# A change to a kernel

A Trainium2 kernel in raw Bass. Each change is traced through the code before it is run; then its result is given, and at the end why.

## The inputs

From the reference program:

~~~python
kernel_name = 'mk_perceiver_d1_seqx_r2_a6c956'
~~~

The reference program's inputs, by name, type and shape:

~~~text
x: float32 [8, 64, 512]
ctx_1024: float32 [8, 1601, 512]
L0_xattn_Wq: float32 [512, 512]
L0_xattn_bq: float32 [512]
L0_xattn_Wk: float32 [512, 512]
L0_xattn_bk: float32 [512]
L0_xattn_Wv: float32 [512, 512]
L0_xattn_bv: float32 [512]
L0_xattn_ln_gamma: float32 [512]
L0_xattn_ln_beta: float32 [512]
L0_attn_q_weight: float32 [512, 16, 32]
L0_attn_v_weight: float32 [512, 16, 32]
L0_attn_out_w: float32 [512, 512]
L0_attn_out_b: float32 [512]
L0_ffn_w_q: float32 [512, 512]
L0_ffn_w_k: float32 [512, 512]
L0_ffn_w_gate: float32 [512, 64]
L0_ffn_value_experts: float32 [8, 8, 512, 64]
L0_ffn_output_experts: float32 [8, 8, 64, 512]
~~~

## The kernel

This version passes the check below. Parts that the changes do not touch are left out, as marked.

~~~python
from contextlib import ExitStack
from math import sqrt
import concourse.bass as bass
from concourse import mybir
F32 = mybir.dt.float32
F32R = mybir.dt.float32r
BF16 = mybir.dt.bfloat16
ALU = mybir.AluOpType
ACT = mybir.ActivationFunctionType
AX_X = mybir.AxisListType.X
P = 128
MASKED = -1e30
LN_EPS = 1e-5
def perceiver_block(nc, a, out):
    B, S, D = a["x"].shape
    T = a["ctx_1024"].shape[1]
    N = B * S
    KC = D // P
    NT = N // P
    ROWS = 4
    CH = T // (P * ROWS)
    REM = T - CH * P * ROWS
    NSLOT = CH * ROWS + 1
    H1 = 16
    D1 = D // H1
    H2 = 8
# ... lines 27 to 37 stand in the diff
        def sem(name):
            return ctx.enter_context(nc.semaphore(name))
        raw = sb("raw", [P, NSLOT, D])
        hi = sb("hi", [P, NSLOT, D], F32R)
        lo = sb("lo", [P, NSLOT, D], F32R)
        xres = sb("xres", [P, NT, D])
        xn = sb("xn", [P, NT, D])
        qT = sb("qT", [P, KC, N])
        g32 = sb("g32", [P, KC, D])
        mb = sb("mb", [P, KC, D])
        wk = sb("wk", [P, KC, D])
        kv = sb("kv", [P, B, D])
        sx = sb("sx", [P, B, D])
        wvh = sb("wvh", [P, KC, D], F32R)
        wvl = sb("wvl", [P, KC, D], F32R)
        gh = sb("gh", [P, KC, D], F32R)
        gl = sb("gl", [P, KC, D], F32R)
        par = sb("par", [P, 3, D])
        psum_tmp = sb("psum_tmp", [P, D])
        bq = sb("bq", [P, KC])
        ident = sb("ident", [P, P])
        identb = sb("identb", [P, P], BF16)
        headmask = sb("headmask", [P, P])
        samepos = sb("samepos", [P, 8])
        apart = sb("apart", [P, 8])
        rowrec = sb("rowrec", [P, KC, 4 * NG])
# ... lines 64 to 69 stand in the diff
        which = sb("which", [P, 32])
        batch_of = sb("batch_of", [P, B])
        ones = sb("ones", [P, 1])
        blank = sb("blank", [P, D], BF16)
# ... lines 74 to 77 left out
        rstd = sb("rstd", [P, NT])
        negmax = sb("negmax", [P, 2, H2])
        rz = sb("rz", [P, 2, H2])
        esum = sb("esum", [P, 2, H2])
# ... lines 82 to 87 stand in the diff
        wv_again = raw[:, 4:8, :]
        wv_raw = sx[:, 4:8, :]
        z = sx[:, 0:4, :]
        tmp = raw[:, 9:11, :]
        wg_raw = raw[:, 8, :].rearrange("p (k n) -> p k n", n=P)
        wg_hi = hi[:, 8, :].rearrange("p (k n) -> p k n", n=P)
        wg_lo = lo[:, 8, :].rearrange("p (k n) -> p k n", n=P)
        sxf = sx[:, :, :].rearrange("p b d -> p (b d)")
        vv = sxf[:, 0:NG * H1 * (D1 + 1)].rearrange("p (g h d) -> p g h d", g=NG, h=H1)
        vals = sxf[:, 0:NT * D].rearrange("p (i h e) -> p i h e", i=NT, h=H2)
        gmT = sxf[0:H2 * NE, 3136:3136 + N]
        oT = xn
        gate_rep = [wk, g32]
        o_buf = [mb, qT]
        gm_rows = nc.dram_tensor("gm_rows", [H2 * NE, N], F32).ap()
        ering = sxf[:, 2112:2112 + 2 * D].rearrange("p (r n) -> p r n", r=2)
        gateT = sxf[:, 3136:3136 + N]
        gsc = raw[:, 11, :].rearrange("p (r n) -> p r n", r=2)
# ... lines 106 to 110 left out
        ps = ctx.enter_context(nc.psum_tensor("ps", [P, 8, 512], F32))
        acc, mir = ps[:, 0:3, :], ps[:, 3:6, :]
        bank = [ps[:, n, :] for n in range(8)]
        ld_x, ld_qv, ld_wq, ld_wv, ld_wk, ld_par, ld_beta = (sem(s) for s in ("ld_x", "ld_qv", "ld_wq", "ld_wv", "ld_wk", "ld_par", "ld_beta"))
        ld_ctx = [sem(f"ld_ctx{c}") for c in range(CH + 1)]
        ld_first, ld_second = sem("ld_first"), sem("ld_second")
        first_hi, first_lo = sem("first_hi"), sem("first_lo")
        ld_bk, ld_bv, ld_wv2, ld_wg = (sem(s) for s in ("ld_bk", "ld_bv", "ld_wv2", "ld_wg"))
        ld_w = [sem("ld_w0"), sem("ld_w1")]
        consts, bfconst, blank_set = sem("consts"), sem("bfconst"), sem("blank_set")
        c_mm, c_done, ld_bq = sem("c_mm"), sem("c_done"), sem("ld_bq")
        s_stats, s_aggr, s_var, s_rstd, s_norm = (
            [sem(f"{s}{n}") for n in range(4)] for s in ("s_stats", "s_aggr", "s_var", "s_rstd", "s_norm"))
        xT_mm, xT_hi, xT_lo = sem("xT_mm"), sem("xT_hi"), sem("xT_lo")
# ... lines 125 to 132 stand in the diff
        bk_near, rk_near, rv_sum, right_near, rb_done, r2_mm, r2_dve, r2_act = (
            sem(s) for s in ("bk_near", "rk_near", "rv_sum", "right_near", "rb_done", "r2_mm", "r2_dve", "r2_act"))
        att_mm, y_done, xb_done, z_done, x1_done, ob_done = (
            sem(s) for s in ("att_mm", "y_done", "xb_done", "z_done", "x1_done", "ob_done"))
        qq_done, vv_mm, vv_done, samepos_done = (sem(s) for s in ("qq_done", "vv_mm", "vv_done", "samepos_done"))
        d_mm, d_add, d_exp, sqb_mm, row_done, d_rec, nv_mm, nv_done, vv_ones = (
            sem(s) for s in ("d_mm", "d_add", "d_exp", "sqb_mm", "row_done", "d_rec", "nv_mm", "nv_done", "vv_ones"))
        lg_mm, mx_done, nm_done, e_done, eT_mm, eT_done = (
            sem(s) for s in ("lg_mm", "mx_done", "nm_done", "e_done", "eT_mm", "eT_done"))
        pT_mm, pT_hi, pT_lo, op_mm, x2_done = (sem(s) for s in ("pT_mm", "pT_hi", "pT_lo", "op_mm", "x2_done"))
        k_done, wg_hi_done, wg_lo_done, gl_mm, gT_done, gl2_mm, ge_done, g_step, gm_done = (
            sem(s) for s in ("k_done", "wg_hi_done", "wg_lo_done", "gl_mm", "gT_done", "gl2_mm", "ge_done", "g_step", "gm_done"))
        gmT_mm, gmT_done, gm_stored = (sem(s) for s in ("gmT_mm", "gmT_done", "gm_stored"))
        ld_rep = [sem("ld_rep0"), sem("ld_rep1")]
        v_zero, v_mm, v_gated, v_added = (sem(s) for s in ("v_zero", "v_mm", "v_gated", "v_added"))
        e_rec, e_scaled, num_mm, oT_done = (sem(s) for s in ("e_rec", "e_scaled", "num_mm", "oT_done"))
        o_mul, o_hi, o_lo, out_mm, fin, st_out = (sem(s) for s in ("o_mul", "o_hi", "o_lo", "out_mm", "fin", "st_out"))
        block = ctx.enter_context(nc.Block())
# ... lines 151 to 154 left out
        def half(h):
            return slice(4 * h, 4 * h + 4)
        def parts(e):
            return NT * (e + 1) if e < 2 else 2 * NT + e - 1
        def of_tile(i):
            return slice(i * P, (i + 1) * P)
        def by_batch(t):
            return t.rearrange("p k (b q) -> p k b q", q=S)
        def vq_bank():
            return bank[7][:, 2 * P:3 * P]
        def num_tile(i):
# ... lines 166 to 172 stand in the diff
            return t[:, 15 * P:16 * P]
        def lower(t):
            return t[:, P:16 * P].rearrange("p (m n) -> p m n", m=3)[:, :, 2 * P:4 * P]
# ... lines 176 to 193 left out
        def spread_heads(t):
            return t[:, 0:P].rearrange("p (c d) -> p c d", d=D1).unsqueeze(2).broadcast_to([P, KC, 4, D1])
        near_heads = headmask[:, :].rearrange("p (j d) -> p j d", d=D1).unsqueeze(1).broadcast_to([P, KC, 4, D1])
# ... lines 197 to 203 left out
        def near4(rows):
            return hm4[rows, :].unsqueeze(1).unsqueeze(3).broadcast_to([rows.stop - rows.start, KC, 4, D1])
        def pair(n):
            return slice(2 * P * n, 2 * P * n + 2 * P)
# ... lines 208 to 224 left out
        def three(pe, dst, wh, wl, xh, xl, first, last):
            pe.matmul(dst, wh, xh, start=first, stop=False)
            pe.matmul(dst, wh, xl, start=False, stop=False)
            return pe.matmul(dst, wl, xh, start=False, stop=last)
# ... lines 229 to 240 stand in the diff
            load_ctx(0, 1)
# ... lines 242 to 247 stand in the diff
            def next_ctx(b, c):
                sp.wait_ge(ctx_sum, b * NADD + (SUMMED[c] - NADD))
                load_ctx(b, c)
            next_ctx(1, 0)
            next_ctx(1, 1)
            sp.dma_start(wk[:, :, :], blocks(a["WkT"])).then_inc(ld_wk, 16)
# ... lines 254 to 262 stand in the diff
            sp.dma_start(left[0:64, :], a["bk"].rearrange("(o d) -> o d", o=1).broadcast_to([64, D])).then_inc(ld_bk, 16)
            sp.dma_start(right, a["bv"].rearrange("(o d) -> o d", o=1).broadcast_to([P, D])).then_inc(ld_bv, 16)
            sp.dma_start(raw[:, half(0), :], blocks(a["qw"])).then_inc(ld_w[0], 16)
            sp.wait_ge(mir_mm, B)
            sp.wait_ge(g_add, 5 * B)
            for t, name in ((gamma, "gamma"), (out_b, "out_b")):
                sp.dma_start(t, a[name].rearrange("(o d) -> o d", o=1).broadcast_to([P, D])).then_inc(ld_par, 16)
# ... lines 270 to 272 left out
            sp.dma_start(raw[:, half(1), :], blocks(a["owT"])).then_inc(ld_w[1], 16)
            sp.wait_ge(gl_done, 3 * B)
            sp.dma_start(g32[:, :, :], blocks(a["vw"])).then_inc(ld_qv, 16)
            sp.wait_ge(w_lo, 3)
            sp.dma_start(raw[:, half(0), :], blocks(a["wq2"])).then_inc(ld_w[0], 16)
# ... lines 278 to 281 left out
            sp.dma_start(raw[:, half(1), :], blocks(a["wk2"])).then_inc(ld_w[1], 16)
            def load_expert(name, e, before):
                sp.wait_ge(w_lo, before)
                sp.dma_start(raw[:, half(e % 2), :], blocks(a[name][e])).then_inc(ld_w[e % 2], 16)
            def load_gates(e):
                rows = gm_rows.rearrange("(k hh e) n -> hh e k n", hh=2, e=NE)
# ... lines 288 to 311 left out
        def _(pool):
            pool.memset(ident[:, :], 0.0).then_inc(consts, 1)
            pool.memset(identb[:, :], 0.0).then_inc(consts, 1)
            pool.memset(headmask[:, :], 1.0).then_inc(consts, 1)
            pool.memset(causal[:, :], 0.0).then_inc(consts, 1)
            pool.memset(ones[:, :], 1.0).then_inc(consts, 1)
# ... lines 318 to 320 left out
            pool.memset(expo[:, :], -0.5).then_inc(consts, 1)
            pool.memset(neghalf[:, :], -0.5).then_inc(consts, 1)
            tie4 = tie[:, :].rearrange("p (g e) -> p g e", e=NE)
            for e in range(NE):
                pool.memset(tie4[:, :, e], float(NE - e)).then_inc(consts, 1)
            pool.wait_ge(consts, 7 + NE)
            for m in (ident, identb):
                pool.affine_select(out=m[:, :], in_=m[:, :], compare_op=ALU.not_equal, fill=1.0, base=0,
                                   pattern=[[-1, P]], channel_multiplier=1).then_inc(consts, 1)
            hm = headmask[:, :].rearrange("p (h d) -> p h d", d=D1)
            pool.affine_select(out=hm, in_=hm, compare_op=ALU.is_ge, fill=0.0, base=0,
                               pattern=[[-D1, 4], [0, D1]], channel_multiplier=1).then_inc(consts, 1)
            pool.wait_ge(consts, 10 + NE)
            pool.affine_select(out=hm, in_=hm, compare_op=ALU.is_ge, fill=0.0, base=D1 - 1,
                               pattern=[[D1, 4], [0, D1]], channel_multiplier=-1).then_inc(consts, 1)
            def rstd_of(n, i):
                pool.wait_ge(s_var[n], i + 1)
                pool.tensor_tensor(rstd[:, i:i + 1], vareps[:, i:i + 1], expo[:, 0:1], ALU.pow).then_inc(s_rstd[n], 1)
# ... lines 339 to 351 stand in the diff
                        pool.wait_ge(sum_out, b)
                    if t in SUMMED:
                        pool.wait_ge(ctx_lo, b * 4 + c + 1)
                    pool.tensor_tensor(psum_tmp[0:k, :], (raw[:, 0, :] if t == 1 else psum_tmp[0:k, :]), raw[0:k, t, :],
                                       ALU.add).then_inc(ctx_sum, 1)
                    n += 1
            def masks():
                cz = causal[:, :].rearrange("p (r j) -> p r j", j=S)
                for n, (fill, base, step) in enumerate(((MASKED, -S, -1), (0.0, -S, 0), (MASKED, 0, -1))):
# ... lines 361 to 372 left out
            pool.wait_ge(sum_out, B)
            for i in range(NT):
                pool.tensor_tensor(xres[:, i, :], xres[:, i, :], beta[:, :], ALU.add).then_inc(xb_done, 1)
# ... lines 376 to 378 left out
            def add_out_b(i):
# ... lines 380 to 382 left out
                pool.tensor_tensor(xres[:, i, :], xres[:, i, :], out_b[:, :], ALU.add).then_inc(ob_done, 1)
# ... lines 384 to 396 left out
            def add_values(e):
                for i in range(NT):
                    pool.wait_ge(v_gated, e * NT + i + 1)
                    v = vals[:, i, :, :]
                    pool.tensor_tensor(v, v, tmp[:, i % 2, :].rearrange("p (h k) -> p h k", k=D2), ALU.add).then_inc(v_added, 1)
            with pool.Fori(0, NE) as e:
                add_values(e)
        @block.scalar
        def _(act):
            def xT_high(n, ks=range(KC)):
                for k in ks:
# ... lines 408 to 418 stand in the diff
                else:
                    act.wait_ge(ld_ctx[c], 16)
                r = ROWS * c + t
                act.activation(hi[:, r, :], raw[:, r, :], ACT.Copy).then_inc(first_hi if t < ROWS - 1 else ctx_hi, 1)
            def cross_rows(b):
# ... lines 424 to 441 stand in the diff
                act.wait_ge(g_add, b * 5 + 5)
                act.wait_ge(gt_mm, b + 1)
                act.activation(lower(ghf), mir[:, 0:2, :].rearrange("p m n -> p (m n)")[:, 0:6 * P].rearrange("p (m n) -> p m n", m=3),
                               ACT.Copy).then_inc(gh_done, 1)
                act.activation(upper(ghf, 5 * P), upper(g32f, 5 * P), ACT.Copy).then_inc(gh_done, 1)
                act.activation(last_block(ghf), last_block(g32f), ACT.Copy).then_inc(gh_done, 1)
            def m_copy(b, ms=range(KC)):
                for m in ms:
                    act.wait_ge(m_mm, b * 4 + m + 1)
                    act.activation(mb[:, m, :], bank[6 + m % 2][:, :], ACT.Copy).then_inc(m_done, 1)
            for c in range(3):
                for t in range(ROWS):
                    first_high(c, t)
            ctx_high(0, 3, True)
            act.wait_ge(ld_wq, 16)
            act.activation(wvh[:, :, :], mb[:, :, :], ACT.Copy).then_inc(w_hi, 1)
# ... lines 458 to 465 stand in the diff
            act.activation(lower(g32f), mir[:, 0:2, :].rearrange("p m n -> p (m n)")[:, 0:6 * P].rearrange("p (m n) -> p m n", m=3),
                           ACT.Copy).then_inc(gh_done, 1)
            ctx_high(1, 1, False)
            act.wait_ge(ld_wv, 16)
            act.wait_ge(q_mm, KC)
            act.activation(wvh[:, :, :], wv_raw, ACT.Copy).then_inc(w_hi, 1)
            act.wait_ge(gh_done, 1)
            act.wait_ge(g_add, 5)
            act.activation(gh[:, :, :], g32[:, :, :], ACT.Copy).then_inc(gh_done, 2)
# ... lines 475 to 512 left out
            def group_spread(n):
                act.wait_ge(r2_mm, n + 1)
                src = group_bank(n).rearrange("p (m d) -> p m d", d=D1)
                dst = kv[:, groups[n][0]:groups[n][1], :].rearrange("p b (c j d) -> p (b c) j d", j=4, d=D1)
# ... lines 517 to 546 left out
            def values_out(g):
                act.wait_ge(vv_mm, g + 1)
                act.activation(vv[:, g, :, 0:D1], vv_bank(g)[:, :].rearrange("p (h d) -> p h d", d=D1), ACT.Copy,
                               scale=INV1).then_inc(vv_done, 1)
# ... lines 551 to 617 left out
        def _(pe):
            def value_query_products():
                pe.wait_ge(ld_qv, 32)
                for c in range(KC):
                    for k in range(KC):
                        for j in range(4):
                            cols = slice(c * P + D1 * j, c * P + D1 * j + D1)
                            mm = pe.matmul(head_block(vq_bank(), c, j), wv_raw[:, k, cols], g32[:, k, cols], start=(k == 0), stop=(k == KC - 1),
                                           skip_group_check=True)
# ... lines 627 to 636 left out
            def first_transposes(part):
                if part == 0:
                    pe.wait_ge(consts, 11 + NE)
                else:
                    pe.wait_ge(xT_lo, 2)
                for k in (2 * part, 2 * part + 1):
                    for i in range(NT):
                        pe.wait_ge(s_norm[0], i + 1)
                        mm = pe.transpose(bank[xT_bank(0, k)][:, i * P:(i + 1) * P], xn[:, i, k * P:(k + 1) * P], ident[:, :])
                    mm.then_inc(xT_mm, 1)
            def first_queries(cs):
                for c in cs:
# ... lines 649 to 652 left out
                    for k in range(KC):
# ... lines 654 to 657 left out
                        cols = slice(c * P, (c + 1) * P)
                        mm = three(pe, bank[6 + c % 2][:, :], wvh[:, k, cols], wvl[:, k, cols], gh[:, k, :], gl[:, k, :],
                                   k == 0, k == KC - 1)
                    mm.then_inc(q_mm, 1)
# ... lines 662 to 668 stand in the diff
                        if first and c < CH:
                            if t == 0:
                                pe.wait_ge(first_hi, 1)
                            elif t < r.stop - 1:
                                pe.wait_ge(first_lo, (ROWS - 1) * c + t - r.start + 1)
                            else:
                                pe.wait_ge(ctx_lo, c + 1)
                        start, stop = t == 0, t == NSLOT - 1
                        if between and t == 2:
                            between()
                        if first and t >= NSLOT - 3 and t != NSLOT - 2:
                            first_transposes((t - NSLOT + 3) // 2)
# ... lines 681 to 708 stand in the diff
                            pe.wait_ge(gh_done, 1)
# ... lines 710 to 723 stand in the diff
                for m, row in enumerate(((blk(c01, 0), blk(c01, 2), blk(c2, 0)),
                                         (blk(c01, 3), blk(c2, 1), blk(c3, 1)),
                                         (blk(c2, 2), blk(c3, 2), blk(c01, 1), blk(c3, 3)))):
                    for n, src in enumerate(row):
                        mm = pe.transpose(mir[:, m, n * P:(n + 1) * P], src, ident[:, :])
                mm.then_inc(mir_mm, 1)
            def g_transposes(b):
                pe.wait_ge(g_add, b * 5 + 5)
                for n, (row, col) in enumerate(((3, 0), (0, 1), (0, 2), (1, 2), (1, 3), (2, 3))):
                    mm = pe.transpose(mir[:, n // 4, (n % 4) * P:(n % 4 + 1) * P], g32[:, row, col * P:(col + 1) * P], ident[:, :])
                mm.then_inc(gt_mm, 1)
            def m_part(b, m, first):
                if first and m == 0:
# ... lines 737 to 739 left out
                if m == 0:
                    pe.wait_ge(gl_done, b * 3 + 3)
                if not first and m == 0:
                    pe.wait_ge(kv_done, b)
                if not (first and m < 2):
                    pe.wait_ge(m_done, b * 4 + m - 1)
                for k in range(KC):
                    rows = slice(m * P, (m + 1) * P)
                    mm = three(pe, bank[6 + m % 2][:, :], gh[:, k, rows], gl[:, k, rows], wvh[:, k, :], wvl[:, k, :],
                               k == 0, k == KC - 1)
                mm.then_inc(m_mm, 1)
            def kv_part(b, cs=range(KC)):
                if cs.start == 0:
                    pe.wait_ge(m_done, b * 4 + 4)
                for c in cs:
                    for k in range(KC):
                        for j in range(4):
                            cols = slice(c * P + D1 * j, c * P + D1 * j + D1)
# ... lines 758 to 761 left out
            def last_kv_part():
                b = B - 1
                for k in range(KC):
# ... lines 765 to 767 left out
                    for c in range(KC):
                        for j in range(4):
                            cols = slice(c * P + D1 * j, c * P + D1 * j + D1)
                            pe.matmul(head_block(bank[6], c, j), wk[:, k, cols], mb[:, k, cols],
                                      start=(k == 0 and c == 0), stop=False, skip_group_check=True)
                for c in range(KC):
                    for j in range(4):
                        cols = slice(c * P + D1 * j, c * P + D1 * j + D1)
# ... lines 776 to 804 left out
            def row_sums():
                pe.wait_ge(half_ones, 2)
                pe.wait_ge(sum_out, B)
                pe.wait_ge(m_done, 4 * (B - 2))
                for odd in range(2):
                    for j in range(4):
                        mm = pe.matmul(bank[7][32 * j:32 * j + 32, :], halves[:, 16 - 16 * odd:48 - 16 * odd], sx[:, 2 * j + odd, :],
                                       start=(odd == 0), stop=(odd == 1))
                mm.then_inc(s_mm, 1)
            def turn_sums():
                pe.wait_ge(srow_done, 1)
                for k in range(KC):
# ... lines 817 to 823 stand in the diff
                    for n in range(2):
                        k = 2 * n + step
                        pe.matmul(bank[0][64 + 32 * n:96 + 32 * n, :], scol[:, k, :], wk[:, k, :], start=(step == 0), stop=(step == 1))
                        mm = pe.matmul(bank[0][32 * n:32 * n + 32, :], scol[:, k, :], wv_again[:, k, :], start=(step == 0), stop=(step == 1))
                mm.then_inc(r_mm, 1)
            def group_corrections(n):
                first, end = groups[n]
# ... lines 831 to 833 left out
                if n == 2:
                    pe.wait_ge(gl_done, 3 * B)
                pe.wait_ge(kv_done, end)
                pe.matmul(group_bank(n), ident[:, :], kv[:, first:end, 0:P], start=True, stop=False, skip_group_check=True)
                pe.wait_ge(rb_done, end)
                at = group_bank(n).rearrange("p (b m) -> p b m", m=P)
                for c in range(KC):
                    for j in range(4):
                        cols = slice(c * P + D1 * j, c * P + D1 * j + D1)
                        mm = pe.matmul(at[D1 * j:D1 * j + D1, :, D1 * c:D1 * c + D1], left[:, cols], raw[:, 4 + first:4 + end, cols],
                                       start=False, stop=True, skip_group_check=True)
                mm.then_inc(r2_mm, 1)
            def attend(i):
# ... lines 847 to 858 left out
                for c in range(KC):
                    for b in (2 * i, 2 * i + 1):
                        cols = slice(c * P, (c + 1) * P)
# ... lines 862 to 898 left out
            def project_1(n, cs):
                for c in cs:
                    if n == 0:
                        pe.wait_ge(y_done, (3, 2, 0, 4)[c])
                    for k in range(KC):
                        if c == 0:
                            pe.wait_ge(xT_lo, KC + KC * n + k + 1)
                        cols = slice(c * P, (c + 1) * P)
# ... lines 907 to 927 left out
            def distances(p):
# ... lines 929 to 931 left out
                for cg in range(2):
                    for j in range(4):
                        row = slice(D1 * j, D1 * j + D1)
                        other = xn[row, 2 * p:2 * p + 2, :].rearrange("p c (g s n) -> p (c g) s n", s=2, n=S)[:, :, cg, :]
                        pe.matmul(ps[S * cg:S * cg + S, near_bank(j), :], neghalf[row, :], other, start=True, stop=False,
                                  skip_group_check=True)
                pe.wait_ge(q_done, KC + 2 * p + 2)
                for c in range(2):
                    for g in range(NG):
                        for cg in range(2):
                            tok = slice(g * P + S * cg, g * P + S * cg + S)
                            for j in range(4):
                                row = slice(D1 * j, D1 * j + D1)
                                dst = ps[S * cg:S * cg + S, near_bank(j), c * 2 * P + g * S:c * 2 * P + g * S + S]
                                mm = pe.matmul(dst, qT[row, 2 * p + c, tok], qT[row, 2 * p + c, tok], start=False, stop=True,
                                               skip_group_check=True)
# ... lines 948 to 1011 left out
            def out_part(i, ks):
                for k in ks:
                    pe.wait_ge(pT_lo, k + 1)
                    rows = slice(i * P, (i + 1) * P)
# ... lines 1016 to 1037 left out
            def queries(c, h):
                if h == 0:
                    pe.wait_ge(x2_done, c + 1)
                for k in range(KC):
                    if c == 0:
                        pe.wait_ge(xT_lo, pair_base(2, h) + k + 1)
                    cols = slice(c * P, (c + 1) * P)
# ... lines 1045 to 1048 left out
            def keys(c):
                for k in range(KC):
                    cols = slice(c * P, (c + 1) * P)
# ... lines 1052 to 1099 left out
            def value_block(e, i):
                if e:
                    pe.wait_ge(v_gated, e * NT + i - 3)
                for k in range(KC):
                    rows = slice(i * P, (i + 1) * P)
# ... lines 1105 to 1136 left out
            def output_products(e):
                pe.wait_ge(w_lo, e + (7 + NE))
                bh, bl = ((wvh, wvl), (gh, gl))[e % 2]
                for i in range(NT):
# ... lines 1141 to 1149 left out
                    for k in range(KC):
                        rows = slice(i * P, (i + 1) * P)
# ... lines 1152 to 1159 left out
        @block.vector
        def _(dve):
            def norm_front(n, i):
                src = xn if n == 1 else xres
                dve.bn_stats(stats[:, i, :], src[:, i, :]).then_inc(s_stats[n], 1)
# ... lines 1165 to 1167 left out
                dve.tensor_scalar(vareps[:, i:i + 1], mv[:, i, 1:2], LN_EPS, None, ALU.add).then_inc(s_var[n], 1)
            def norm_back(n, i):
                src = xn if n == 1 else xres
                dve.wait_ge(s_rstd[n], i + 1)
                dve.tensor_scalar(xn[:, i, :], src[:, i, :], mv[:, i, 0:1], rstd[:, i:i + 1],
                                  ALU.subtract, ALU.mult).then_inc(s_norm[n], 1)
            def xT_low(n, ks=range(KC)):
                for k in ks:
                    dve.wait_ge(xT_hi, KC * (n + n // 2) + k + 1)
                    dve.tensor_tensor(gl[:, k, :], bank[xT_bank(n, k)][:, :], gh[:, k, :].bitcast(F32), ALU.subtract).then_inc(xT_lo, 1)
            def query_copy(k):
# ... lines 1179 to 1202 stand in the diff
                dve.tensor_tensor(g, g, mir[:, :, 0:3 * P], ALU.add).then_inc(g_add, 1)
                g = last_block(g32f)
                dve.tensor_tensor(g, g, mir[:, 2, 3 * P:4 * P], ALU.add).then_inc(g_add, 1)
            def gl_lower(b):
                dve.wait_ge(gh_done, b * 3 + 1)
                dve.tensor_tensor(lower(glf), mir[:, 0:2, :].rearrange("p m n -> p (m n)")[:, 0:6 * P].rearrange("p (m n) -> p m n", m=3),
                                  lower(ghf).bitcast(F32), ALU.subtract).then_inc(gl_done, 1)
            def gl_upper(b):
                dve.wait_ge(g_add, b * 5 + 5)
                dve.wait_ge(gh_done, b * 3 + 3)
                dve.tensor_tensor(upper(glf, 5 * P), upper(g32f, 5 * P), upper(ghf, 5 * P).bitcast(F32), ALU.subtract).then_inc(gl_done, 1)
                dve.tensor_tensor(last_block(glf), last_block(g32f), last_block(ghf).bitcast(F32), ALU.subtract).then_inc(gl_done, 1)
            def kv_keep(b):
                dve.wait_ge(kv_mm, b + 1)
                dve.tensor_copy(kv[:, b, 0:P], bank[6][:, 0:P]).then_inc(kv_done, 1)
            def kv_spread(b):
                dve.wait_ge(kv_mm, b + 1)
# ... lines 1220 to 1226 stand in the diff
                else:
                    dve.wait_ge(ctx_hi, c + 1)
                r = ROWS * c + t
                dve.tensor_tensor(lo[:, r, :], raw[:, r, :], hi[:, r, :].bitcast(F32), ALU.subtract
                                  ).then_inc(first_lo if t < ROWS - 1 else ctx_lo, 1)
            dve.memset(blank[:, :], 0.0).then_inc(blank_set, 1)
            for c in range(2):
                for t in range(ROWS):
# ... lines 1235 to 1245 left out
            xT_low(0, (0, 1))
            def wq_part(ks, done):
                dve.tensor_tensor(wvl[:, ks, :], mb[:, ks, :], wvh[:, ks, :].bitcast(F32), ALU.subtract).then_inc(done, 1)
            dve.wait_ge(w_hi, 1)
# ... lines 1250 to 1264 stand in the diff
            ctx_low(1, 2)
            ctx_low(1, 3)
            dve.wait_ge(gh_done, 3)
            dve.tensor_tensor(gl[:, :, :], g32[:, :, :], gh[:, :, :].bitcast(F32), ALU.subtract).then_inc(gl_done, 3)
            dve.tensor_reduce(samepos[:, :], ident[:, :].rearrange("p (m q) -> p q m", q=8), AX_X, ALU.add).then_inc(samepos_done, 1)
            dve.wait_ge(samepos_done, 1)
            dve.tensor_scalar(apart[:, :], samepos[:, :], 1.0, -MASKED, ALU.subtract, ALU.mult).then_inc(samepos_done, 1)
            dve.tensor_reduce(hm4[:, :], ident[:, :].rearrange("p (n j) -> p j n", j=4), AX_X, ALU.add).then_inc(pick_done, 1)
# ... lines 1273 to 1282 stand in the diff
                ctx_low(b, 1)
# ... lines 1284 to 1293 stand in the diff
            gl_upper(B - 2)
            for c in range(2, 4):
                ctx_low(B - 1, c)
            def w_low(n, slot):
                dve.wait_ge(w_hi, n + 3)
# ... lines 1299 to 1306 stand in the diff
            dve.wait_ge(r_mm, 1)
            dve.wait_ge(ld_bv, 16)
            dve.scalar_tensor_tensor(out=right[top, :], in0=right[top, :], scalar=0.5 * T, in1=bank[0][top, :],
                                     op0=ALU.mult, op1=ALU.add).then_inc(rv_sum, 1)
            dve.tensor_tensor(by_tile(left[low, :]), by_tile(bank[0][low, :]), near4(low), ALU.mult).then_inc(rk_near, 1)
            dve.wait_ge(rv_sum, 1)
            dve.wait_ge(pick_done, 3)
            dve.tensor_tensor(by_tile(right), by_tile(right), near4(slice(0, P)), ALU.mult).then_inc(right_near, 1)
            w_low(W_Q1, 0)
            def group_spread(n):
                dve.wait_ge(r2_mm, n + 1)
                for b in range(groups[n][0], groups[n][1]):
                    m = b - groups[n][0]
                    dve.tensor_tensor(by_head_of(kv[:, b, :]), spread_heads(group_bank(n)[:, m * P:(m + 1) * P]), near_heads,
                                      ALU.mult).then_inc(r2_dve, 1)
            def last_gl_low():
                dve.wait_ge(gh_done, B * 3 - 1)
                dve.tensor_tensor(upper(glf, 5 * P), upper(g32f, 5 * P), upper(ghf, 5 * P).bitcast(F32), ALU.subtract).then_inc(gl_done, 1)
                dve.tensor_tensor(last_block(glf), last_block(g32f), last_block(ghf).bitcast(F32), ALU.subtract).then_inc(gl_done, 1)
                dve.wait_ge(gh_done, B * 3)
                dve.tensor_tensor(lower(glf), mir[:, 0:2, :].rearrange("p m n -> p (m n)")[:, 0:6 * P].rearrange("p (m n) -> p m n", m=3),
                                  lower(ghf).bitcast(F32), ALU.subtract).then_inc(gl_done, 1)
# ... lines 1329 to 1556 left out
def kernel(x, ctx_1024, L0_xattn_Wq, L0_xattn_bq, L0_xattn_Wk, L0_xattn_bk, L0_xattn_Wv, L0_xattn_bv,
# ... lines 1558 to 1562 left out
    D = x.shape[-1]
# ... lines 1564 to 1585 left out
~~~

## The check

Each version is built for the chip and then run in the instruction-level simulator with its race detector on. The run must end, and the outputs must be finite and agree with the reference within bounds. A version can fail by a data race, a semaphore race, a deadlock, NaN or inf, wrong values, a read of memory that it has not written, or a refusal by the build. The simulator fills memory that was never written with NaN and refuses most reads of bytes that still belong to an earlier tile.

## Change 1, to the kernel above

~~~diff
--- before.py
+++ after.py
@@ -27,11 +27,12 @@
     D2 = D // H2
     NE = 8
     NG = S // 16
+    HALF = REM - 1
     INV1 = 1.0 / sqrt(D1)
     SCALE2 = float(D2) ** -0.5
     NADD = NSLOT - 1
     SUMMED = [ROWS * c + ROWS - 1 for c in range(CH)] + [NADD]
-    assert (N, D, KC, NT, CH, NG) == (512, 512, 4, 4, 3, 4) and 0 < REM < P
+    assert (N, D, KC, NT, CH, NG) == (512, 512, 4, 4, 3, 4) and 2 * HALF == P
     with ExitStack() as ctx:
         def sb(name, shape, dt=F32):
             return ctx.enter_context(nc.sbuf_tensor(name, shape, dt))
@@ -64,6 +65,7 @@
         causal = sb("causal", [P, 4 * P], BF16)
         neghalf = sb("neghalf", [P, S])
         cb = sb("cb", [P, KC, P])
+        tail_col = sb("tail_col", [P, KC])
         scol = sb("scol", [P, KC, 4 * B])
         halves = sb("halves", [P, 48])
         hm4 = sb("hm4", [P, 4])
@@ -82,6 +84,7 @@
         erec = sb("erec", [P, 2, H2])
         gamma, beta, out_b = par[:, 0, :], kv[:, B - 1, :], par[:, 2, :]
         cross = par
+        tail_row = cb[:, :, :].rearrange("p k n -> p (k n)")
         g32f, ghf, glf = (t[:, :, :].rearrange("p k n -> p (k n)") for t in (g32, gh, gl))
         left, right, srow = raw[:, 12, :], raw[:, 11, :], raw[:, 10, :]
         row_terms = psum_tmp[:, :].rearrange("p (c j g q) -> p c j g q", c=KC, j=4, q=8)
@@ -125,8 +128,8 @@
         w_hi, w_lo, wq_low = sem("w_hi"), sem("w_lo"), sem("wq_low")
         q_mm, q_done = sem("q_mm"), sem("q_done")
         ctx_hi, ctx_lo, ctx_sum, sum_out = (sem(s) for s in ("ctx_hi", "ctx_lo", "ctx_sum", "sum_out"))
-        gram_mm, cr_act, cr_dve, g_up, mir_mm, g_add, gt_mm, gh_done, gl_done = (
-            sem(s) for s in ("gram_mm", "cr_act", "cr_dve", "g_up", "mir_mm", "g_add", "gt_mm", "gh_done", "gl_done"))
+        gram_mm, cr_act, ld_tail, g_tail, mir_mm, g_add, gt_mm, gh_done, gl_done = (
+            sem(s) for s in ("gram_mm", "cr_act", "ld_tail", "g_tail", "mir_mm", "g_add", "gt_mm", "gh_done", "gl_done"))
         m_mm, m_done, kv_mm, kv_done = (sem(s) for s in ("m_mm", "m_done", "kv_mm", "kv_done"))
         half_ones, s_mm, srow_done, sT_mm, s_done, r_mm, pick_done = (
             sem(s) for s in ("half_ones", "s_mm", "srow_done", "sT_mm", "s_done", "r_mm", "pick_done"))
@@ -166,7 +169,9 @@
             pair_of_banks = ps[:, 2 * (i // 2):2 * (i // 2) + 2, 2 * P * (i % 2):2 * P * (i % 2) + 2 * P]
             return pair_of_banks.rearrange("p b (k q) -> p k b q", q=S)
         def chunk(c):
-            return (slice(ROWS * c, ROWS * c + ROWS), P) if c < CH else (slice(CH * ROWS, CH * ROWS + 1), REM)
+            return slice(ROWS * c, ROWS * c + ROWS) if c < CH else slice(CH * ROWS, CH * ROWS + 1)
+        def landed(c):
+            return 16 if c < CH else 32
         def upper(t, bank_step):
             return t[:, 0:3 * bank_step].rearrange("p (m n) -> p m n", m=3)[:, :, 0:3 * P]
         def last_block(t):
@@ -229,12 +234,21 @@
         @block.sync
         def _(sp):
             def load_ctx(b, c):
-                r, k = chunk(c)
                 if c < CH:
                     src = a["ctx_1024"][b, c * P * ROWS:(c + 1) * P * ROWS, :].rearrange("(p r) d -> p r d", r=ROWS)
+                    sp.dma_start(raw[:, chunk(c), :], src).then_inc(ld_ctx[c], 16)
                 else:
-                    src = a["ctx_1024"][b, CH * P * ROWS:T, :].rearrange("p (r d) -> p r d", r=1)
-                sp.dma_start(raw[0:k, r, :], src).then_inc(ld_ctx[c], 16)
+                    src = a["ctx_1024"][b, CH * P * ROWS:T - 1, :].rearrange("p (r d) -> p r d", r=1)
+                    for rows in (slice(0, HALF), slice(HALF, P)):
+                        sp.dma_start(raw[rows, chunk(c), :], src).then_inc(ld_ctx[c], 16)
+            def load_tail(b):
+                sp.dma_start(tail_row, a["ctx_1024"][b, T - 1:T, :].broadcast_to([P, D])).then_inc(ld_tail, 16)
+                sp.dma_start(tail_col[:, :], a["ctx_1024"][b, T - 1, :].rearrange("(k p) -> p k", p=P),
+                             allow_slow_non_contiguous=True).then_inc(ld_tail, 16)
+            def next_tail(b):
+                sp.wait_ge(sum_out, b)
+                sp.wait_ge(g_add, b * 5 - 4)
+                load_tail(b)
             for t, n, landed in ((0, 1, ld_first), (1, 1, ld_second), (2, 2, ld_ctx[0])):
                 sp.dma_start(raw[:, t:t + n, :], a["ctx_1024"][0, 0:P * ROWS, :].rearrange("(p r) d -> p r d", r=ROWS)[:, t:t + n, :]
                              ).then_inc(landed, 16)
@@ -242,6 +256,7 @@
             sp.dma_start(xres[:, :, :], a["x"].rearrange("b s d -> (b s) d").rearrange("(i p) d -> p i d", p=P)).then_inc(ld_x, 16)
             load_ctx(0, 2)
             load_ctx(0, 3)
+            load_tail(0)
             sp.dma_start(mb[:, :, :], blocks(a["WqT"])).then_inc(ld_wq, 16)
             sp.dma_start(wv_raw, blocks(a["WvT"])).then_inc(ld_wv, 16)
             sp.dma_start(bq[:, :], a["bq"].rearrange("(k p) -> p k", p=P), allow_slow_non_contiguous=True).then_inc(ld_bq, 16)
@@ -254,9 +269,11 @@
             next_ctx(1, 2)
             next_ctx(1, 3)
             sp.dma_start(beta, a["beta"].rearrange("(o d) -> o d", o=1).broadcast_to([P, D])).then_inc(ld_beta, 16)
+            next_tail(1)
             with sp.Fori(2, B) as b:
                 for c in range(CH + 1):
                     next_ctx(b, c)
+                next_tail(b)
             sp.wait_ge(ctx_lo, 4 * B)
             sp.wait_ge(ctx_sum, NADD * B)
             sp.dma_start(wv_again, blocks(a["WvT"])).then_inc(ld_wv2, 16)
@@ -339,13 +356,13 @@
             def sums(b, first):
                 n = 0
                 for t in range(1, NSLOT):
-                    c, k = (t // ROWS, P) if t < CH * ROWS else (CH, REM)
+                    c, k = (t // ROWS, P) if t < CH * ROWS else (CH, HALF)
                     if first and t == 1:
                         pool.wait_ge(ld_first, 16)
                         pool.wait_ge(ld_second, 16)
                         pool.wait_ge(wq_low, 1)
                     elif t % ROWS == 0 or t == (2 if first else 1):
-                        pool.wait_ge(ld_ctx[c], b * 16 + 16)
+                        pool.wait_ge(ld_ctx[c], b * landed(c) + landed(c))
                     if t > 1:
                         pool.wait_ge(ctx_sum, b * NADD + n)
                     elif not first:
@@ -408,11 +425,13 @@
                     act.wait_ge(xT_mm, KC * (n + n // 2) + k + 1)
                     act.activation(gh[:, k, :], bank[xT_bank(n, k)][:, :], ACT.Copy).then_inc(xT_hi, 1)
             def ctx_high(b, c, first):
-                r, k = chunk(c)
-                act.wait_ge(ld_ctx[c], b * 16 + 16)
+                r = chunk(c)
+                act.wait_ge(ld_ctx[c], b * landed(c) + landed(c))
                 if not first:
                     act.wait_ge(gram_mm, b * 4 + c - 3)
-                act.activation(hi[0:k, r, :], raw[0:k, r, :], ACT.Copy).then_inc(ctx_hi, 1)
+                if c == CH:
+                    act.activation(lo[0:HALF, r, :], raw[0:HALF, r, :], ACT.Copy, scale=0.5)
+                act.activation(hi[:, r, :], raw[:, r, :], ACT.Copy).then_inc(ctx_hi, 1)
             def first_high(c, t):
                 if c == 0 and t < 2:
                     act.wait_ge((ld_first, ld_second)[t], 16)
@@ -424,18 +443,11 @@
                 act.wait_ge(gram_mm, b * 4 + 4)
                 act.wait_ge(mir_mm, b)
                 act.wait_ge(g_add, b * 5)
-                for m in range(2):
+                for m in range(3):
                     act.activation(cross[:, m, :], bank[3 + m][:, :], ACT.Copy).then_inc(cr_act, 1)
                 if isinstance(b, int) and b == B - 1:
                     act.wait_ge(s_mm, 1)
                     act.activation(srow, bank[7][:, :], ACT.Copy).then_inc(srow_done, 1)
-                act.wait_ge(gh_done, b * 3)
-                act.wait_ge(gl_done, b * 3)
-                act.wait_ge(gt_mm, b)
-                upper_copy()
-            def upper_copy():
-                act.activation(upper(g32f, 5 * P), acc[:, :, 0:3 * P], ACT.Copy).then_inc(g_up, 1)
-                act.activation(last_block(g32f), acc[:, 2, 3 * P:4 * P], ACT.Copy).then_inc(g_up, 1)
             def gh_high(b):
                 act.wait_ge(m_mm, b * 4)
                 act.wait_ge(gl_done, b * 3)
@@ -458,8 +470,7 @@
             xT_high(0, (0, 1))
             xT_high(0, (2, 3))
             act.wait_ge(gram_mm, 4)
-            upper_copy()
-            for m in range(2):
+            for m in range(3):
                 act.activation(cross[:, m, :], bank[3 + m][:, :], ACT.Copy).then_inc(cr_act, 1)
             ctx_high(1, 0, False)
             act.wait_ge(gt_mm, 1)
@@ -662,7 +673,7 @@
             def gram(b, first, between=None):
                 second = isinstance(b, int) and b == 1
                 for c in range(CH + 1):
-                    r, kk = chunk(c)
+                    r = chunk(c)
                     if not first or c == CH:
                         pe.wait_ge(ctx_lo, b * 4 + c + 1)
                     for t in range(r.start, r.stop):
@@ -681,28 +692,30 @@
                         if start and not first:
                             pe.wait_ge(g_add, b * 5)
                         block = [slice(m * P, (m + 1) * P) for m in range(KC)]
-                        hb = hi[0:kk, t, :].rearrange("p (j n) -> p j n", n=P)
-                        lb = lo[0:kk, t, :].rearrange("p (j n) -> p j n", n=P)
+                        hb = hi[:, t, :].rearrange("p (j n) -> p j n", n=P)
+                        lb = lo[:, t, :].rearrange("p (j n) -> p j n", n=P)
                         high = ((block[0], acc[:, 0, 0:3 * P], hb[:, 0:3, :], True, False), (block[1], acc[:, 1, 0:3 * P], hb[:, 1:4, :], True, False),
                                 (block[2], acc[:, 2, 0:2 * P], hb[:, 2:4, :], True, True), (block[3], acc[:, 2, 2 * P:4 * P], hb[:, 0:4:3, :], False, True))
                         def high_product(m):
                             cols, dst, x, opens, closes = high[m]
-                            pe.matmul(dst, hi[0:kk, t, cols], x, start=start and opens, stop=stop and closes, skip_group_check=True)
+                            if t < CH * ROWS:
+                                pe.matmul(dst, hi[:, t, cols], x, start=start and opens, stop=t == CH * ROWS - 1 and closes,
+                                          skip_group_check=True)
                         if first and start:
                             for m in range(KC):
                                 high_product(m)
                             pe.wait_ge(first_lo, 1)
-                        w = hi[0:kk, t, block[0]]
+                        w = hi[:, t, block[0]]
                         if not (first and start):
                             high_product(0)
                         pe.matmul(acc[:, 0, P:3 * P], w, lb[:, 1:3, :], start=False, stop=stop, skip_group_check=True)
                         pe.matmul(mir[:, 2, 0:2 * P], w, lb[:, 0:4:3, :], start=start, stop=stop, skip_group_check=True)
-                        w = hi[0:kk, t, block[1]]
+                        w = hi[:, t, block[1]]
                         if not (first and start):
                             high_product(1)
                         pe.matmul(acc[:, 1, P:3 * P], w, lb[:, 2:4, :], start=False, stop=stop, skip_group_check=True)
                         pe.matmul(mir[:, 2, 2 * P:4 * P], w, lb[:, 0:2, :], start=False, stop=stop, skip_group_check=True)
-                        w = hi[0:kk, t, block[2]]
+                        w = hi[:, t, block[2]]
                         if not (first and start):
                             high_product(2)
                         if start and second:
@@ -710,14 +723,14 @@
                         elif start and not first:
                             pe.wait_ge(gl_done, b * 3 - 2)
                         pe.matmul(mir[:, 0, :], w, lb, start=start, stop=stop, skip_group_check=True)
-                        w = hi[0:kk, t, block[3]]
+                        w = hi[:, t, block[3]]
                         if not (first and start):
                             high_product(3)
                         mm = pe.matmul(mir[:, 1, :], w, lb, start=start, stop=stop, skip_group_check=True)
                     mm.then_inc(gram_mm, 1)
             def mirror(b):
-                pe.wait_ge(cr_act, b * 2 + 2)
-                pe.wait_ge(cr_dve, b + 1)
+                pe.wait_ge(cr_act, b * 3 + 3)
+                pe.wait_ge(g_add, b * 5 + 3)
                 c2, c3 = cross[:, 0, :], cross[:, 1, :]
                 blk = lambda row, n: row[:, n * P:(n + 1) * P]
                 c01 = cross[:, 2, :]
@@ -817,7 +830,7 @@
                     mm = pe.transpose(bank[7][:, k * P:(k + 1) * P], srow[:, k * P:(k + 1) * P], ident[:, :])
                 mm.then_inc(sT_mm, 1)
             def sum_rows():
-                pe.wait_ge(g_up, 2 * B)
+                pe.wait_ge(g_add, 5 * B - 2)
                 pe.wait_ge(s_done, 1)
                 pe.wait_ge(ld_wv2, 16)
                 for step in range(2):
@@ -1179,24 +1192,33 @@
                 dve.wait_ge(q_mm, k + 1)
                 dve.tensor_scalar(qT[:, k, :], bank[6 + k % 2][:, :], bq[:, k:k + 1], INV1, ALU.add, ALU.mult).then_inc(q_done, 1)
             def ctx_low(b, c):
-                r, k = chunk(c)
+                r = chunk(c)
+                rows = slice(0, P) if c < CH else slice(HALF, P)
                 dve.wait_ge(ctx_hi, b * 4 + c + 1)
-                dve.tensor_tensor(lo[0:k, r, :], raw[0:k, r, :], hi[0:k, r, :].bitcast(F32), ALU.subtract).then_inc(ctx_lo, 1)
-            def cross_copy(b, first):
+                dve.tensor_tensor(lo[rows, r, :], raw[rows, r, :], hi[rows, r, :].bitcast(F32), ALU.subtract).then_inc(ctx_lo, 1)
+            def by_block(t):
+                return t.rearrange("p (m n) -> p m n", n=P)
+            def with_tail(b, first):
                 dve.wait_ge(gram_mm, b * 4 + 4)
+                dve.wait_ge(ld_tail, b * 32 + 32)
                 if not first:
-                    dve.wait_ge(mir_mm, b)
-                dve.tensor_copy(cross[:, 2, :], mir[:, 2, :]).then_inc(cr_dve, 1)
-            def g_sums(b, first):
-                dve.wait_ge(g_up, b * 2 + 2)
-                dve.wait_ge(cr_act, b * 2 + 2)
-                dve.wait_ge(cr_dve, b + 1)
+                    dve.wait_ge(gh_done, b * 3)
+                    dve.wait_ge(gt_mm, b)
+                for m, cols in enumerate((slice(0, 3), slice(1, 4), slice(2, 4), slice(0, 4, 3))):
+                    n = 3 if m < 2 else 2
+                    at = (0, 0, 0, 2)[m]
+                    dve.scalar_tensor_tensor(out=by_block(g32[:, m, :])[:, cols, :], in0=by_block(tail_row)[:, cols, :],
+                                             scalar=tail_col[:, m:m + 1], in1=by_block(acc[:, min(m, 2), :])[:, at:at + n, :],
+                                             op0=ALU.mult, op1=ALU.add).then_inc(g_tail, 1)
+            def straight_sums(b):
+                dve.wait_ge(g_tail, b * 4 + 4)
                 g = g32f[:, 0:10 * P].rearrange("p (m n) -> p m n", m=2)[:, :, 0:P]
-                dve.tensor_tensor(g, g, cross[:, 2, :].rearrange("p (m n) -> p m n", n=P)[:, 0:4:3, :], ALU.add).then_inc(g_add, 1)
+                dve.tensor_tensor(g, g, by_block(mir[:, 2, :])[:, 0:4:3, :], ALU.add).then_inc(g_add, 1)
                 g = g32[:, 2, 2 * P:4 * P]
-                dve.tensor_tensor(g, g, cross[:, 0, 2 * P:4 * P], ALU.add).then_inc(g_add, 1)
-                g = g32[:, 3, :].rearrange("p (m n) -> p m n", n=P)[:, 0:4:3, :]
-                dve.tensor_tensor(g, g, cross[:, 1, :].rearrange("p (m n) -> p m n", n=P)[:, 0:4:3, :], ALU.add).then_inc(g_add, 1)
+                dve.tensor_tensor(g, g, mir[:, 0, 2 * P:4 * P], ALU.add).then_inc(g_add, 1)
+                g = by_block(g32[:, 3, :])[:, 0:4:3, :]
+                dve.tensor_tensor(g, g, by_block(mir[:, 1, :])[:, 0:4:3, :], ALU.add).then_inc(g_add, 1)
+            def turned_sums(b):
                 dve.wait_ge(g_add, b * 5 + 3)
                 dve.wait_ge(mir_mm, b + 1)
                 g = upper(g32f, 5 * P)
@@ -1220,7 +1242,9 @@
                 dve.tensor_tensor(by_head_of(kv[:, b, :]), spread_heads(bank[6]), near_heads, ALU.mult).then_inc(kv_done, 1)
             def sum_copy(b):
                 dve.wait_ge(ctx_sum, b * NADD + NADD)
-                dve.tensor_scalar(sx[:, b, :], psum_tmp[:, :], 1.0, None, ALU.mult).then_inc(sum_out, 1)
+                dve.wait_ge(ld_tail, b * 32 + 32)
+                dve.scalar_tensor_tensor(out=sx[:, b, :], in0=tail_row, scalar=ident[:, 0:1], in1=psum_tmp[:, :],
+                                         op0=ALU.mult, op1=ALU.add).then_inc(sum_out, 1)
             def first_low(c, t):
                 if t < ROWS - 1:
                     dve.wait_ge(first_hi, (ROWS - 1) * c + t + 1)
@@ -1250,15 +1274,17 @@
             wq_part(slice(0, 3), wq_low)
             xT_low(0, (2, 3))
             wq_part(slice(3, 4), w_lo)
-            cross_copy(0, True)
+            with_tail(0, True)
             dve.wait_ge(ld_bq, 16)
+            straight_sums(0)
             query_copy(0)
-            g_sums(0, True)
             query_copy(1)
+            turned_sums(0)
             ctx_low(1, 0)
             query_copy(2)
             ctx_low(1, 1)
             query_copy(3)
+            dve.wait_ge(consts, 11 + NE)
             sum_copy(0)
             dve.wait_ge(w_hi, 2)
             dve.tensor_tensor(wvl[:, :, :], wv_raw, wvh[:, :, :].bitcast(F32), ALU.subtract).then_inc(w_lo, 1)
@@ -1273,10 +1299,11 @@
             dve.tensor_reduce(which[:, :], ident[:, :].rearrange("p (n j) -> p n j", j=4), AX_X, ALU.add).then_inc(pick_done, 1)
             dve.wait_ge(pick_done, 2)
             dve.tensor_reduce(batch_of[:, :], which[:, :].rearrange("p (r b) -> p b r", b=B), AX_X, ALU.add).then_inc(pick_done, 1)
-            cross_copy(1, False)
-            g_sums(1, False)
+            with_tail(1, False)
+            straight_sums(1)
             ctx_low(2, 0)
             sum_copy(1)
+            turned_sums(1)
             gl_lower(1)
             kv_keep(0)
             with dve.Fori(2, B - 1) as b:
@@ -1284,10 +1311,11 @@
                 gl_upper(b - 1)
                 for c in range(2, 4):
                     ctx_low(b, c)
-                cross_copy(b, False)
+                with_tail(b, False)
+                straight_sums(b)
                 ctx_low(b + 1, 0)
                 sum_copy(b)
-                g_sums(b, False)
+                turned_sums(b)
                 gl_lower(b)
                 kv_keep(b - 1)
             ctx_low(B - 1, 1)
@@ -1299,8 +1327,9 @@
                 dve.tensor_tensor(lo[:, half(slot), :], raw[:, half(slot), :], hi[:, half(slot), :].bitcast(F32),
                                   ALU.subtract).then_inc(w_lo, 1)
             sum_copy(B - 1)
-            cross_copy(B - 1, False)
-            g_sums(B - 1, False)
+            with_tail(B - 1, False)
+            straight_sums(B - 1)
+            turned_sums(B - 1)
             dve.wait_ge(ld_bk, 16)
             top, low = slice(0, 64), slice(64, P)
             dve.tensor_tensor(by_tile(left[top, :]), by_tile(left[top, :]), near4(top), ALU.mult).then_inc(bk_near, 1)
~~~

### Trace

1. Diff in order.
 - Constants: `HALF = REM - 1`, with the assert `2 * HALF == P`, so HALF=64, REM=65, T=1601, NSLOT=13, NADD=12.
 - Buffers: `tail_col` [P,4] is added (16 bytes per partition), and `tail_row` is a view of `cb`.
 - Semaphores: `cr_dve` and `g_up` are replaced by `ld_tail` and `g_tail`.
 - `chunk` returns only a slice, and `landed(c)` is 16 or 32.
 - SP: the last chunk is loaded twice (partitions 0-63 and 64-127), plus `load_tail` and `next_tail`.
 - Pool: `sums` uses HALF rows and `landed`.
 - ACT: a new write of `lo[0:HALF, r, :]`. Three copies fill `cross`, and `upper_copy` is gone.
 - PE: `gram` uses 128 partitions and skips high products at t=12. The waits of `mirror` and `sum_rows` change.
 - DVE: `ctx_low` covers rows 64-127 for c=3. `with_tail`, `straight_sums` and `turned_sums` are new, and `sum_copy` adds the tail.

2. Arithmetic of slot 12. Both halves of hi hold hi(x). lo holds round(0.5x)=0.5·hi above and lo(x) below. The cross product is C = 0.5·hiᵀhi + hiᵀlo, and C+Cᵀ = hiᵀhi + hiᵀlo + loᵀhi. That is what the removed high product and the old low products gave. Diagonal blocks get C and Cᵀ from `straight_sums` and `turned_sums`. Block (0,1) gets its C inside acc. The values agree.

3. Start and stop flags. Banks 0 and 1 still get low products at t=12 with `stop`. Bank 2 gets only high products, and its stop moves to `t == CH * ROWS - 1` = 11. `start` remains at t=0. No bank is left open.

4. Row 1600. `with_tail` for m=0 takes column blocks 0..2 from acc bank 0, slots 0..2. m=1 takes blocks 1..3 from bank 1, m=2 takes 2,3 from bank 2 slots 0,1, and m=3 takes 0,3 from bank 2 slots 2,3. These match the `high` tuple. `tail_col[p,m]` is x[128m+p], the row factor wanted. Each instruction has one PSUM input, which VectorE may take. `sum_copy` multiplies the broadcast row by `ident[:, 0:1]`, 1 on partition 0 only, so the tail counts once; Pool sums 64 rows of slot 12. `wait_ge(consts, 11 + NE)` stands before the first `sum_copy`.

5. Does the loop variable `landed` in SP break the function? It is local to `_(sp)`, and `load_ctx` never calls `landed()`. Pool and ACT see the outer function. Two DMAs of 16 give 32 per batch: waits are 32 at b=0, 96 at b=2 and 32B at B-1. Each needs every outstanding part, and the next pair is issued only after `ctx_sum` reaches b·12. That closes early fills.

6. `ld_tail` gets 32 per batch, waited as 32, 64, ..., 32B. `next_tail(b)` waits `sum_out >= b` and `g_add >= 5b-4`, the first increment of `straight_sums(b-1)`, itself behind `g_tail >= 4b`. Both readers of `tail_row` and the reader of `tail_col` are done. Other users of `cb` are in lines left out.

7. The new ACT write of lo has no increment. Who publishes it? The next ACT instruction increments `ctx_hi`, DVE waits on that, then raises `ctx_lo` for PE. The Trainium skill's PSUM page calls the ScalarE queue strict FIFO. The printed code already relies on this kind of cover on DVE: `first_low` t=0..2 read raw, yet reload of raw[0:4] is held through `ctx_lo` of t=3. Reuse of lo waits `gram_mm >= 4b` at c=3, all of the previous gram. This is ordered.

8. WAR on g32. ACT formerly waited gh_done, gl_done and gt_mm; `with_tail` keeps gh_done 3b and gt_mm b. The dropped gl_done concerns DVE's own reads. In the loop `gl_upper(b-1)` precedes `ctx_low(b, 3)`, whose ctx_lo feeds gram(b), whose gram_mm DVE awaits. For b=1 the self-waits on samepos_done and pick_done follow the read. For B-1 the order is again gl_upper, ctx_low. Closed.

9. PSUM reuse. `mirror(b)` waits cr_act 3b+3 and g_add 5b+3, so both readers of banks 3-5 are finished. gram(b+1) opens acc after g_add 5(b+1). `sum_rows` writes bank 0 after g_add 5B-2 = 5(B-1)+3, behind all four `with_tail` reads. No write meets an unfinished read.

10. Read against read. `straight_sums` waits only `g_tail`, while ACT copies `bank[3 + m]`. Both read banks 3, 4 and 5 in one window with no edge between them. The Trainium skill's PSUM page counts two engines reading one bank and quadrant at the same time as a collision. Estimated from VectorE's 120+FD and ScalarE's 172+FD cycles: ACT's three copies take about 1.7 µs after gram_mm, and DVE first spends about 1.85 µs on four operations in banks 0-2, then reads bank 5. ACT would normally have finished, but no semaphore says so. Neither access writes, so no value depends on order. This is a possible conflict, not a certain one.

11. Deadlock. `mirror(b)` now needs `with_tail(b)`, hence gt_mm b and gh_done 3b. gram(b) itself waits `gl_done >= 3b-2`, which needs g_transposes(b-1) (for b=1, gh_done 1 needs gt_mm 1), so gt_mm stands before mirror. gh_high(b-1) precedes cross_rows(b) on ACT, as the removed wait on gh_done 3b required. SP at next_tail(b) needs straight_sums(b-1) and sum_copy(b-1). Between them DVE needs ctx(b,0), issued earlier on SP. At b=1, DVE reaches sum_copy(0) through ctx(1,0) and ctx(1,1), also issued earlier. At B-1, `row_sums` needs sum_copy(B-1), which precedes with_tail(B-1). No cycle appears.

12. Legality and first reads. Rows 64-127 of raw slot 12 are loaded before hi copies them, and all operands of the half-height subtraction start at partition 64. `cross[:, 2, :]` is now written by ACT and covered by cr_act 3b+3. ACT.Copy with a scale also stands in `values_out`. Nothing unwritten is read.

13. Weighing. Arithmetic, counts, write ordering and progress all close. The riskiest new write is the unsignalled lo copy, closed by the following `ctx_hi` increment. What remains is the unordered same-bank reading of step 10, which a strict bank checker could report; by the estimate the reads fall apart in time. The forecast is a pass, with a data race as the main alternative.

Verdict before the run: it passes the check (chance of passing: 66 in 100).

### Result

The version failed with a data race.

~~~text
PsumBankConflict: PSUM bank conflict (core 0): DVE READ(ps) and the earlier Activation READ(ps) both use PSUM bank 5, partitions 0-31, and nothing orders them: the earlier instruction is Activation instruction #22 and engine DVE is only synchronized with Activation instructions through #19.
Prior Instruction I-496 : ACT Activation out=[dt.float32@par_set+1024:[[1536, 128], [1, 512]]] in=[dt.float32@ps_set+2560:[[4096, 128], [1, 512]], 0, 1, 0] func=ActivationFunctionType.Copy  update:S[cr_act]++1
Current Instruction I-4214 : DVE TensorTensor wait:S[g_tail]>=4 out=[dt.float32@g32_set:[[2048, 128], [640, 2], [1, 128]]] in=[dt.float32@g32_set:[[2048, 128], [640, 2], [1, 128]], dt.float32@ps_set+2560:[[4096, 128], [384, 2], [1, 128]]] op=AluOpType.add  update:S[g_add]++1
~~~

## Why change 1 failed

Another version passed the same check. Against the failing version:

~~~diff
--- before.py
+++ after.py
@@ -729,7 +729,6 @@
                         mm = pe.matmul(mir[:, 1, :], w, lb, start=start, stop=stop, skip_group_check=True)
                     mm.then_inc(gram_mm, 1)
             def mirror(b):
-                pe.wait_ge(cr_act, b * 3 + 3)
                 pe.wait_ge(g_add, b * 5 + 3)
                 c2, c3 = cross[:, 0, :], cross[:, 1, :]
                 blk = lambda row, n: row[:, n * P:(n + 1) * P]
@@ -1212,6 +1211,7 @@
                                              op0=ALU.mult, op1=ALU.add).then_inc(g_tail, 1)
             def straight_sums(b):
                 dve.wait_ge(g_tail, b * 4 + 4)
+                dve.wait_ge(cr_act, b * 3 + 3)
                 g = g32f[:, 0:10 * P].rearrange("p (m n) -> p m n", m=2)[:, :, 0:P]
                 dve.tensor_tensor(g, g, by_block(mir[:, 2, :])[:, 0:4:3, :], ALU.add).then_inc(g_add, 1)
                 g = g32[:, 2, 2 * P:4 * P]
~~~

On gram completion, ACT runs `act.activation(cross[:, m, :], bank[3 + m][:, :], ACT.Copy)` for m = 0, 1, 2, reading banks 3, 4 and 5. DVE runs `with_tail`, then `straight_sums`, whose only wait is `dve.wait_ge(g_tail, b * 4 + 4)`, a DVE-raised semaphore. Its first add reads `mir[:, 2, :]`, bank 5 (offset 2560 = 5 × 512 elements), while the third ACT copy, I-496, may still be reading it. The message says DVE is synchronized with Activation only through #19, and that copy is #22. The adds on `mir[:, 0, ...]` and `mir[:, 1, :]` likely have the same gap with banks 3 and 4.

The old `g_sums` waited `cr_act` and `cr_dve` and read the SBUF copies in `cross`. The change moved the operands to PSUM and dropped that wait.

The repair adds `dve.wait_ge(cr_act, b * 3 + 3)` in `straight_sums`, a real cure: all three copies finish first. `mirror` may lose its own wait because `g_add` at 5b + 3 now implies it.

The deciding rule is the Trainium skill's PSUM page: different engines on one bank and quadrant at once collide, reads included. A chip whose reads overlap raises `PSUM_COLLISION` and mostly returns wrong data; whether they overlap here is not run.

The trace in hindsight. Step 10 found the exact pair and missing edge, then called it "a possible conflict, not a certain one" on estimated durations. The check asks for ordering, and `dve.wait_ge(g_tail, b * 4 + 4)` supplies none against ACT, so the detector's objection was foreseeable. Its "Neither access writes, so no value depends on order" contradicts the PSUM page it cites: colliding reads mostly return wrong data. The timing estimate also assumed both engines start together, though each has its own queue and waits. Step 13 then let the estimate decide.

Step 9 asserted "both readers of banks 3-5 are finished" for the later write by `mirror`. That holds, but it never covered the two readers against each other.

Slot 12 of `lo` and `hi` is read by PE only after the later copy's `ctx_hi`; neither run reported the uncounted write of step 7, and the passing version keeps it. A simulator pass settles nothing about the chip.

To carry over. When a change makes an engine read a PSUM bank directly instead of an SBUF copy, look for a semaphore between it and every other engine's access to that bank, reads included; an estimate of durations is no substitute.
